# A change to a kernel

A Trainium2 kernel in Tile. Each change is traced through the code before it is run; then its result is given, and at the end why.

## The inputs

The reference program's inputs, by name, type and shape:

~~~text
x: float32 [2708, 512]
adj: int32 [2708, 2708]
L0_gnn_W_nb: float32 [512, 512]
L0_gnn_b_nb: float32 [512]
L0_gnn_W_line: float32 [512, 512]
L0_gnn_b_line: float32 [512]
L1_gnn_W_self: float32 [512, 512]
L1_gnn_b_self: float32 [512]
L1_gnn_W_nb: float32 [512, 512]
L1_gnn_b_nb: float32 [512]
L1_gnn_W_comb: float32 [1024, 512]
L1_gnn_b_comb: float32 [512]
L2_gnn_W: float32 [8, 512, 64]
L2_gnn_a: float32 [8, 128]
L3_gnn_W1: float32 [8, 512, 64]
L3_gnn_a1: float32 [8, 128]
L3_gnn_Wo: float32 [512, 512]
L3_gnn_ao: float32 [1024]
L3_gnn_lin1_w: float32 [512, 1024]
L3_gnn_lin1_b: float32 [1024]
L3_gnn_lin2_w: float32 [1024, 512]
L3_gnn_lin2_b: float32 [512]
~~~

## The kernel

This version passes the check below. Parts that the changes do not touch are left out, as marked.

~~~python
from contextlib import ExitStack, nullcontext
from itertools import chain
import concourse.bass as bass
import concourse.tile as tile
from concourse import mybir, bass_isa
from concourse.masks import make_identity
from concourse._compat import with_exitstack
F32 = mybir.dt.float32
F32R = mybir.dt.float32r
BF16 = mybir.dt.bfloat16
F8 = mybir.dt.float8e4
AF = mybir.ActivationFunctionType
OP = mybir.AluOpType
AX = mybir.AxisListType
PSUM = bass.MemoryType.PSUM
P = 128
D = 512
KD = D // P
EPS = 1e-5
ALPHA = 0.2
# ... lines 21 to 34 left out
):
    nc = tc.nc
    N = x.shape[0]
    NT = -(-N // P)
    FULL = N // P
    H, HO = l2_w.shape[0], l2_w.shape[2]
    HC = HO + 1
    FF = l3_lin1_w.shape[1]
    KF = FF // P
    def rows(t):
        return min(P, N - t * P)
    def bcast(vec, n):
        return bass.AP(tensor=vec.tensor, offset=vec.offset, ap=[[0, P], [1, n]])
    const = ctx.enter_context(tc.tile_pool(name="const", bufs=1))
    big = ctx.enter_context(tc.tile_pool(name="big", bufs=1))
    dram = ctx.enter_context(tc.tile_pool(name="dram", bufs=1, space=bass.MemoryType.DRAM))
    ident = const.tile([P, P], F32, name="ident")
    make_identity(nc, ident)
    identb = const.tile([P, P], BF16, name="identb")
    nc.vector.tensor_copy(identb, ident)
    G = 8
    ones = const.tile([P, P], F32, name="ones")
    nc.vector.memset(ones, 1.0)
    half = const.tile([P, 1], F32, name="half")
    nc.vector.memset(half, -0.5)
    iso = const.tile([P, NT], F32, name="iso")
    has = const.tile([P, NT], F32, name="has")
    rdeg = const.tile([P, NT], F32, name="rdeg")
    rkeep = const.tile([P, NT], F32, name="rkeep")
    dcol = const.tile([P, NT, H], F32, name="dcol")
    nc.vector.memset(dcol, 0.0)
    maskT = big.tile([P, NT, NT * P], F8, name="maskT")
    r0_dram = dram.tile([N, D], F32, name="r0_dram")
    x1_dram = dram.tile([N, D], F32, name="x1_dram")
    z1_dram = dram.tile([N, D], F32, name="z1_dram")
    x2_dram = dram.tile([N, D], F32, name="x2_dram")
# ... lines 71 to 76 stand in the diff
            if behind:
                tc.add_manual_dep(i, behind[0], mybir.DependencyInfo(
                    mybir.DependencyClass.NoSync, mybir.DependencyReason.DATA), reason="order")
            behind[:] = [i.name]
    def as_it_comes(ins):
        return ins
    def layer_norm(pool, y, n, dst, on_scalar=False):
        st = pool.tile([P, 6], F32, name="ln_st")
        nc.vector.bn_stats(st[:n], y)
        mv = pool.tile([P, 2], F32, name="ln_mv")
        nc.vector.bn_aggr(mv[:n], st[:n])
        rs = pool.tile([P, 1], F32, name="ln_rs")
        nc.vector.tensor_scalar(rs[:n], mv[:n, 1:2], EPS, None, op0=OP.add)
        nc.gpsimd.tensor_tensor(rs[:n], rs[:n], half[:n], OP.pow)
        if not on_scalar:
            nc.vector.tensor_scalar(dst, y, mv[:n, 0:1], rs[:n], op0=OP.subtract, op1=OP.mult)
            return
        nc.vector.scalar_tensor_tensor(mv[:n, 0:1], mv[:n, 0:1], -1.0, rs[:n], op0=OP.mult, op1=OP.mult)
        nc.scalar.activation(dst, y, AF.Identity, bias=mv[:n, 0:1], scale=rs[:n])
    def transposed(pool, psum, src, n, name, order=as_it_comes):
        ps = psum.tile([P, KD, P], F32, name="ps_tr")
        for k in range(KD):
            order(nc.tensor.transpose(ps[:, k, :n], src[:, k * P:(k + 1) * P], ident[:n, :n]))
        dst = pool.tile([P, KD, P], F32, name=name)
        nc.scalar.copy(dst[:, :, :n], ps[:, :, :n])
        return dst
    def transpose_weight(room, psum, dst, src):
        for ki in range(KD):
            wr = room[ki]
            nc.sync.dma_start(wr, src[ki * P:(ki + 1) * P, :])
            ps = psum.tile([P, KD, P], F32, name="ps_tr")
            for ko in range(KD):
                pe(nc.tensor.transpose(ps[:, ko, :], wr[:, ko * P:(ko + 1) * P], ident))
            nc.vector.tensor_copy(dst[:, :, ki * P:(ki + 1) * P], ps)
    fast = ctx.enter_context(ExitStack())
    ahead = fast.enter_context(tc.tile_pool(name="ahead", bufs=2))
    def weight_tile():
        return ahead.tile([P, KD, 2, D // 2 + H], F32, name="w", bufs=1)
# ... lines 115 to 125 left out
    def fetched(src, t, n, pool=ahead, name="rows", bufs=None):
        x_ = pool.tile([P, D], F32, name=name, bufs=bufs or (3 if pool is ahead else None))
        nc.sync.dma_start(x_[:n], src[t * P:t * P + n, :])
        return x_[:n]
# ... lines 130 to 139 left out
    wa = const.tile([P, 3, KD, 2, H], F32, name="wa")
    def leaky(dst, u):
        return nc.vector.scalar_tensor_tensor(dst, u, 0.01, u, op0=OP.mult, op1=OP.max)
    with ExitStack() as phase:
# ... lines 144 to 155 left out
        ps_tr = phase.enter_context(tc.tile_pool(name="ps_tr", bufs=2, space=PSUM))
        ps_mm = phase.enter_context(tc.tile_pool(name="ps_mm", bufs=1, space=PSUM))
        ps_a = phase.enter_context(tc.tile_pool(name="ps_a", bufs=4, space=PSUM))
        sums = lambda dtype=F32, shape=(P, D): ps_a.tile(list(shape), dtype, name="acc", tag="acc")
        sm = phase.enter_context(tc.tile_pool(name="l01", bufs=2))
        def bias(src):
            b = sm.tile([P, D], F32, name="bias", bufs=1)
            nc.scalar.dma_start(b, src)
            return b
        highs = {}
        def keep_y(t, n, pm):
            highs[t] = nc.scalar.copy(yH[:n, t, :], pm[:n])
# ... lines 168 to 173 stand in the diff
        HERE = NT - 8
        cuts = [(b, min(b + 4, NT)) for b in range(0, NT, 4)]
        cuts = cuts[-1:] + cuts[:-1]
        turns = [t for b in cuts for t in range(*b)]
        def load_mask(i, m):
            n = rows(turns[i])
            nc.gpsimd.dma_start(m[:n], adj[turns[i] * P:turns[i] * P + n, :], max_dma_last_dim=N * 2)
            return m
        def count(i, m):
            t, n = turns[i], rows(turns[i])
            nc.scalar.activation(m[:n], m[:n], AF.Sigmoid, bias=gate[:n], scale=STEP, accum_out=cnts[:n, t:t + 1])
        def place(i, m, places, part, of):
            n = rows(turns[i])
            c0, c1 = N * part // of, N * (part + 1) // of
            nc.vector.tensor_tensor_scan(places[:n, :c1 - c0], m[:n, c0:c1], over[:n].to_broadcast([n, c1 - c0]),
                                         places[:n, c0 - N * (part - 1) // of - 1:][:, :1] if part else -KEEP - 0.5,
                                         OP.add, OP.min)
            return nc.vector.tensor_mul(m[:n, c0:c1], m[:n, c0:c1], places[:n, :c1 - c0])
        def turn(i, m, psum, order=as_it_comes):
            t, n = turns[i], rows(turns[i])
            for g0 in range(0, NT, G):
                g1 = min(g0 + G, NT)
                ps = psum()
                for j in range(g0, g1):
                    w = rows(j)
                    order(nc.tensor.transpose(ps[:w, j - g0, :n], m[:n, j * P:j * P + w], identb[:n, :n]))
                parts = [(P, g0, min(g1, FULL))] + ([(rows(FULL), FULL, NT)] if g1 > FULL else [])
                for w, a, b in parts:
                    if a < b:
                        nc.scalar.activation(maskT[:w, a:b, t * P:t * P + n], ps[:w, a - g0:b - g0, :n], AF.Sign,
                                             saturate=False)
                yield
        def rows_of(src):
            return early(2, NT, lambda t: fetched(src, t, rows(t)))
        with ExitStack() as ph:
            st = ph.enter_context(tc.tile_pool(name="l0a", bufs=1))
            wnT, wlT = weight(), weight2
            room = [maskT[:, G + k, :4 * D].bitcast(F32) for k in range(2 * KD)]
            xs = rows_of(x)
            xTs = early(0, NT, lambda t, order=as_it_comes: transposed(ahead, ps_tr, xs(t), rows(t), "xT", order))
            transpose_weight(room[:KD], ps_tr, wnT, l0_w_nb)
            lows = {}
            for t in range(2):
                xT = xTs(t, order=pe)
                lows[t] = keep_y(t, P, product(xT, P, wnT, 0, pe))
            transpose_weight(room[KD:], ps_tr, wlT, l0_w_line)
            b_line = bias(bcast(l0_b_line, D))
            masks = early(1, HERE, lambda i: load_mask(i, st.tile([P, N], BF16, name="m", bufs=3)))
            masks(0)
            nc.gpsimd.memset(maskT[:, NT - 1, :], 0.0)
            nc.gpsimd.memset(maskT[:, :, N:], 0.0)
            counted = turned = 0
            for t in range(NT):
                n = rows(t)
                if t > 1:
                    lows[t] = keep_y(t, n, product(xTs(t, order=pe), n, wnT, 0, pe))
                xT = xTs(t)
                if t + 1 < NT:
                    xTs(t + 1, order=pe)
                while turned < counted - (t + 1 < NT):
                    for _ in turn(turned, masks(turned), lambda: sums(BF16, (P, G, P)), pe):
                        pass
                    turned += 1
                now = counted < min(HERE, -(-(t - 1) * HERE // (NT - 5)))
                if now:
                    m, places = masks(counted), st.tile([P, N // 2], BF16, name="places", bufs=1)
                    with tc.issue_after(highs[t].ins):
                        count(counted, m)
                    with tc.issue_after(lows[t].ins):
                        place(counted, m, places, 0, 2)
                pm = product(xT, n, wlT, 1, pe)
                u = sm.tile([P, D], F32, name="u")
                nc.vector.tensor_add(u[:n], pm[:n], b_line[:n])
                leaky(u[:n], u[:n])
                low = nc.vector.tensor_add(u[:n], u[:n], xs(t))
                nc.gpsimd.dma_start(r0_dram[t * P:t * P + n, :], u[:n])
                if now:
                    with tc.issue_after(low.ins):
                        place(counted, m, places, 1, 2)
                    counted += 1
        with ExitStack() as ph:
            st = ph.enter_context(tc.tile_pool(name="l0b", bufs=1))
            b_nb = bias(bcast(l0_b_nb, D))
            def kept(b, j):
                w = (b[1] - b[0]) * P
                kT = st.tile([P, 4 * P], F32R, name="kT", bufs=2)
                made = nc.scalar.activation(kT[:, :w], maskT[:, j, b[0] * P:b[0] * P + w], AF.Relu, scale=-1.0)
                return kT, made
            def other_masks():
                def room(i):
                    r = (ahead.tile([P, 2 * KD * (D + 2 * H)], BF16, name="w", tag="w", bufs=1) if i % 2 else
                         st.tile([P, 2 * KD * D], BF16, name="spare", tag="spare"))
                    m = r[:, :N]
                    load_mask(i, m)
                    return m, r[:, N:N + N // 4 + 1]
                got = {HERE: room(HERE)}
                for i in range(HERE, NT):
                    if i + 1 < NT:
                        got[i + 1] = room(i + 1)
                    m, places = got.pop(i)
# ... lines 274 to 284 left out
                    psum = (ps_mm.tile([P, G, P], BF16, name=f"pm{k % 2}") for k in range(3))
                    for _ in turn(i, m, lambda: next(psum)):
                        yield
                nc.vector.tensor_scalar(iso, cnts, 0.5, None, op0=OP.is_lt)
                nc.vector.tensor_scalar(rdeg, cnts, 1.0, None, op0=OP.max)
                nc.vector.reciprocal(rdeg, rdeg)
            def reciprocals(ts_):
                nc.vector.tensor_scalar(has[:, ts_], cnts[:, ts_], 0.5, None, op0=OP.is_gt)
                one = rkeep[:, ts_]
                nc.vector.tensor_scalar(one, cnts[:, ts_], KEEP, 1.0, op0=OP.min, op1=OP.max)
                nc.vector.reciprocal(one, one)
            def finish(ts_, us):
                for t in ts_:
                    n, u = rows(t), us[t]
                    r0 = fetched(r0_dram, t, n)
                    nc.vector.tensor_add(u[:n], u[:n], b_nb[:n])
                    leaky(u[:n], u[:n])
                    yield
                    nc.vector.scalar_tensor_tensor(u[:n], u[:n], has[:n, t:t + 1], r0, op0=OP.mult, op1=OP.add)
                    layer_norm(sm, u[:n], n, u[:n])
                    nc.gpsimd.dma_start(x1_dram[t * P:t * P + n, :], u[:n])
                    yield
            wnb, wself = [], weight2
            acc = sm.tile([P, D], F32, name="u")
            bias1 = sm.tile([P, D], F32, name="bias1", bufs=1)
            def weights1():
                spare = st.tile([P, KD, D], F32, name="spare", tag="spare")
                first = weight()
                nc.sync.dma_start(bias1, bcast(l1_b_comb, D))
                for i, (w_in, b_in, wc, dst) in enumerate(((l1_w_self, l1_b_self, first, wself),
                                                           (l1_w_nb, l1_b_nb, spare, None))):
# ... lines 316 to 321 left out
                    if dst is None:
                        dst = weight()
                        wnb.append(dst)
                    for m in range(KD):
                        xT = transposed(ahead, ps_tr, fetched(w_in, m, P), P, "xT")
                        yield
                        nc.scalar.copy(dst[:, m, :], product(xT, P, wc, 1))
                        if i == 0 and m == 0:
                            nc.vector.tensor_scalar(acc, wc[:, 0, :], bc[:, 0:1], None, op0=OP.mult)
                        else:
                            nc.vector.scalar_tensor_tensor(acc, wc[:, m, :], bc[:, m:m + 1], acc,
                                                           op0=OP.mult, op1=OP.add)
                        yield
                pm = ps_mm.tile([P, D], F32, name="pm1")
                nc.tensor.matmul(pm, ones, acc, start=True, stop=True)
                nc.vector.tensor_add(bias1, pm, bias1)
                yield
            def vectors():
                spare = st.tile([P, KD, D], F32, name="spare", tag="spare")
                steps = [(layer, i, k) for layer in range(len(atts)) for i in range(2) for k in range(KD)]
                def load(s):
                    layer, i, k = steps[s]
                    w_src, w_view, a_srcs, heads = atts[layer]
                    ab, wr = spare[:, s // KD % 2, :], spare[:, 2 + s % 2, :]
# ... lines 346 to 351 left out
                for s, (layer, i, k) in enumerate(steps):
# ... lines 353 to 355 left out
                    nc.vector.tensor_reduce(wa[:, layer, k, i, :heads],
                                            wr.rearrange("p (h o) -> p h o", h=heads), AX.X, OP.add)
                    yield
            todo, both = iter(()), chain(other_masks(), weights1(), vectors())
            kT, nxt_made = kept(cuts[0], 0)
            for i, b in enumerate(cuts):
                ts_ = range(*b)
                pa = {t: sums() for t in ts_}
                for j in range(NT):
                    if j + 1 < NT:
                        nxt, nxt_made = kept(b, j + 1)
                    elif i + 1 < len(cuts):
                        nxt, nxt_made = kept(cuts[i + 1], 0)
                    for t in ts_:
                        for y in (yH, yL):
                            nc.tensor.matmul(pa[t], kT[:, (t - b[0]) * P:(t - b[0] + 1) * P], y[:, j, :],
                                             start=(j == 0 and y is yH), stop=(j == NT - 1 and y is yL))
                    kT = nxt
                    if j % 3:
                        next(todo, None)
                    with tc.issue_after(nxt_made.ins):
                        next(both, None)
                with tc.issue_after(nxt_made.ins):
                    reciprocals(slice(*b))
                us = {}
                for t in ts_:
                    n = rows(t)
                    us[t] = st.tile([P, D], F32, name=f"u{t - b[0]}")
                    nc.scalar.activation(us[t][:n], pa[t][:n], AF.Copy, scale=rkeep[:n, t:t + 1])
# ... lines 385 to 387 left out
            xs = rows_of(x1_dram)
            xTs = early(0, NT, lambda t: transposed(ahead, ps_tr, xs(t), rows(t), "xT"))
            for t in range(NT):
                n = rows(t)
                xT = xTs(t)
                keep_y(t, n, product(xT, n, wnb[0], 0))
# ... lines 394 to 396 left out
                pm = product(xT, n, wself, 1)
                u = sm.tile([P, D], F32, name="u")
                nc.vector.tensor_add(u[:n], pm[:n], bias1[:n])
                nc.gpsimd.dma_start(z1_dram[t * P:t * P + n, :], u[:n])
                next(todo, None)
        with ExitStack() as ph:
            st = ph.enter_context(tc.tile_pool(name="l1b", bufs=2))
            for t in range(NT):
                n = rows(t)
                x1 = fetched(x1_dram, t, n, st, "x1")
                z1 = fetched(z1_dram, t, n, st, "z1")
                pa = sums()
                for g0 in range(0, NT, G):
                    g1 = min(g0 + G, NT)
                    mf = st.tile([P, G, P], F32R, name="mf")
                    nc.scalar.copy(mf[:, :g1 - g0, :], maskT[:, g0:g1, t * P:(t + 1) * P])
                    for j in range(g0, g1):
                        for y in (yH, yL):
                            nc.tensor.matmul(pa, mf[:, j - g0, :], y[:, j, :],
                                             start=(j == 0 and y is yH), stop=(j == NT - 1 and y is yL))
                u = sm.tile([P, D], F32, name="u")
                nc.vector.scalar_tensor_tensor(u[:n], pa[:n], rdeg[:n, t:t + 1], z1, op0=OP.mult, op1=OP.add)
                nc.vector.scalar_tensor_tensor(u[:n], u[:n], 0.0, x1, op0=OP.max, op1=OP.add)
                layer_norm(sm, u[:n], n, u[:n])
                nc.gpsimd.dma_start(x2_dram[t * P:t * P + n, :], u[:n])
    late = fast.enter_context(tc.tile_pool(name="late", bufs=1))
    R2 = late.tile([P, NT, D], F32, name="R2")
    nc.gpsimd.memset(R2[:, NT - 1, :], 0.0)
    vcol = late.tile([P, NT + 2, H], F32, name="vcol")
    bcol = late.tile([P, NT, H], F32, name="bcol")
    parts_m = late.tile([P, NT, H, 3], BF16, name="parts_m")
    parts_c = late.tile([P, NT, H, 12], BF16, name="parts_c")
    for c in (parts_m, parts_c):
        nc.gpsimd.memset(c, 0.0)
    pairs_c = parts_c.rearrange("p t (q k) c -> p t q k c", k=2)
    pick_m = late.tile([P, 4, H], F32, name="pick_m")
    pick_c = late.tile([P, 4, 2, 2], F32, name="pick_c")
    for g in range(4):
        rows_m = ident[:, 32 * g:32 * g + 3 * H].rearrange("p (h i) -> p h i", i=3)
# ... lines 436 to 443 stand in the diff
    for c in (ucol, ecol, vcol, bcol):
        nc.gpsimd.memset(c, 0.0)
    rcs = late.tile([P, 2, H, 12], F32, name="rcs")
    okc = const.tile([P, 4], F32, name="okc")
    nc.vector.tensor_scalar(rdeg, iso, 0.0, None, op0=OP.is_equal, op1=OP.add, accum_out=okc[:, 3:4])
    expected = float(P * NT * (2 * H + 2))
    def split(pool, dst, src):
        rest = pool.tile([P, NT, H], F32, name="rest", bufs=1)[:, :src.shape[1], :src.shape[2]]
# ... lines 452 to 456 left out
    def project(name, source, layer, v_dram, cuts, turned=None, first=None):
        w_src, w_view, _, heads = atts[layer]
# ... lines 459 to 462 left out
                src = (w_src[4 * a:4 * a + 4, k * P:(k + 1) * P, :].rearrange("h p o -> p h o") if heads > 1 else
                       w_src[k * P:(k + 1) * P, a * D // 2:(a + 1) * D // 2].rearrange("p (h o) -> p h o", h=1))
                nc.scalar.dma_start(w[:, k, a, :D // 2].rearrange("p (h o) -> p h o", h=hh), src)
        nc.gpsimd.tensor_copy(w[:, :, :, D // 2:D // 2 + heads], wa[:, layer, :, :, :heads])
        with ExitStack() as ph:
            sm = ph.enter_context(tc.tile_pool(name=f"{name}_s", bufs=2))
            ps_tr = ph.enter_context(tc.tile_pool(name=f"{name}_ptr", bufs=2, space=PSUM))
            ps_v, ps_mm = (ph.enter_context(tc.tile_pool(name=f"{name}_{k}", bufs=2, space=PSUM))
                           for k in (("pv", "pmm") if first else ("pmm", "pv")))
            if not first:
                ps_v, ps_mm = ps_mm, ps_v
            width = max(z - a for a, z in cuts) * P
            xs = early(1, NT, lambda t: source(sm, t, rows(t)))
            xTs = early(0, NT, lambda t: transposed(ahead, ps_tr, xs(t), rows(t), "xT"))
            if turned:
                cuts_ = [(t, t + 1) for t in range(3)] + [(t, min(t + 2, NT)) for t in range(3, NT, 2)]
                parts = early(2, len(cuts_), lambda i: ready[i] if i in ready else turned(sm, *cuts_[i]))
                xTs = lambda t: parts(t if t < 3 else (t - 3) // 2 + 3)[:, :, ((t - 3) % 2 if t > 2 else 0) * P:][:, :, :P]
            vrows, bs, scaled = {}, {}, {}
            def keep_v(t):
                n = rows(t)
                a, z = next(c for c in cuts if c[0] <= t < c[1])
                if t == a:
                    vrows[a] = sm.tile([heads, width], F32, name="vrow", bufs=1)
                vrow = vrows[a]
                ps = ps_v.tile([P, P], F32, name="ps_v")
                nc.tensor.transpose(ps[:heads, :n], bs[t][:n, :heads], ident[:n, :n])
                nc.scalar.activation(vrow[:, (t - a) * P:(t - a) * P + n], ps[:heads, :n], AF.Exp, scale=ALPHA - 1.0)
                if t == z - 1:
                    cols = slice(a * P, a * P + (z - 1 - a) * P + n)
                    nc.sync.dma_start(v_dram[:, cols], vrow[:, :cols.stop - cols.start])
            for t in range(NT):
                n = rows(t)
                xT = xTs(t)
                if t + 1 < NT:
                    xTs(t + 1)
                pm = [ps_mm.tile([P, D // 2 + H], F32, name=f"pm{a}") for a in range(2)]
                twice = heads > 1 and t == LAST
                if twice:
                    nc.gpsimd.memset(xT[:, :, n:TWIN], 0.0)
                    nc.gpsimd.tensor_copy(xT[:, :, TWIN:TWIN + n], xT[:, :, :n])
                elif t == LAST:
                    nc.gpsimd.memset(R2[TWIN:2 * TWIN, LAST, :], 0.0)
                m = TWIN + n if twice else n
                for k in range(KD):
                    for a in range(2):
                        nc.tensor.matmul(pm[a][:m, :D // 2 + heads], xT[:, k, :m], w[:, k, a, :D // 2 + heads],
# ... lines 510 to 513 left out
                nc.vector.tensor_copy(d, pm[1][:n, D // 2:D // 2 + heads])
                b = bs[t] = sm.tile([P, H], F32, name="b")
                nc.vector.tensor_scalar(b[:n, :heads], pm[0][:n, D // 2:D // 2 + heads], -RANGE, RANGE,
                                        op0=OP.max, op1=OP.min)
                if twice:
                    for k in range(2):
                        at = slice(k * TWIN, k * TWIN + n)
                        d2 = pm[1][at, D // 2 + k:D // 2 + heads:2]
                        nc.scalar.activation(ecol[at, t, k::2], d2, AF.Exp, scale=ALPHA)
                        for i in range(2):
                            nc.scalar.activation(ucol[at, t, i::2], d2, AF.Exp, scale=1.0 - ALPHA)
                        for a in range(2):
                            view = lambda y: y.rearrange("p (h k o) -> p h k o", k=2, o=HO)[:, :, k]
                            nc.vector.tensor_mul(view(R2[at, t, a * D // 2:(a + 1) * D // 2]), view(pm[a][at, :D // 2]),
                                                 ecol[at, t, a * hh + k:(a + 1) * hh:2, None].to_broadcast([n, hh // 2, HO]))
                else:
                    nc.scalar.activation(ecol[:n, t, :heads], d, AF.Exp, scale=ALPHA)
                    nc.scalar.activation(ucol[:n, t, :heads], d, AF.Exp, scale=1.0 - ALPHA)
                with tc.issue_after(scaled[t - 1].ins) if first and t else nullcontext():
                    made = first(t) if first else None
                for a in range(0 if twice else 2):
                    to, src = R2[:n, t, a * D // 2:(a + 1) * D // 2], pm[a][:n, :D // 2]
                    if heads > 1:
                        with tc.issue_after(made.ins) if made else nullcontext():
                            scaled[t] = nc.vector.tensor_mul(to.rearrange("p (h o) -> p h o", h=hh),
                                                             src.rearrange("p (h o) -> p h o", h=hh),
                                                             ecol[:n, t, a * hh:(a + 1) * hh, None].to_broadcast([n, hh, HO]))
                    else:
                        scaled[t] = nc.scalar.activation(to, src, AF.Copy, scale=ecol[:n, t, 0:1])
                if heads > 1:
                    nc.scalar.activation(vcol[:n, t, :], b[:n, :], AF.Exp, scale=ALPHA - 1.0)
                    nc.gpsimd.tensor_scalar(bcol[:m, t, :], ucol[:m, t, :], -STEP * (1.0 + 2.0 ** -22), None,
                                            op0=OP.mult)
                a, z = next(c for c in cuts if c[0] <= t < c[1])
# ... lines 548 to 560 left out
            nc.vector.tensor_scalar(sq, sq, RANGE * RANGE, None, op0=OP.is_le, op1=OP.add,
                                    accum_out=okc[:, layer:layer + 1])
            return scaled
    class Weights:
        def __init__(self, stack, name, blocks, v_dram):
            self.blocks, self.v_dram = blocks, v_dram
            self.W = max(self.width(b) for b in range(len(blocks)))
            self.pool = stack.enter_context(tc.tile_pool(name=f"{name}_att", bufs=2))
        def width(self, b):
            return sum(rows(t) for t in range(*self.blocks[b]))
        def load(self, b, h):
            c0, w = self.blocks[b][0] * P, self.width(b)
            v = self.pool.tile([P, self.W], F32, name="v_bc", bufs=3 if self.W > 512 else 2)
            nc.sync.dma_start(v[:, :w], self.v_dram[h, c0:c0 + w].partition_broadcast(P))
            return v
        def weights(self, b, h, j, v):
            c0, w = self.blocks[b][0] * P, self.width(b)
# ... lines 578 to 581 left out
        def load_both(self, b, h0):
            c0, w = self.blocks[b][0] * P, self.width(b)
            v = weight_tile().rearrange("p k a c -> p (k a c)")
            for h, a, z in ((h0, 0, TWIN), (h0 + 1, TWIN, P)):
                nc.sync.dma_start(v[a:z, :w], self.v_dram[h, c0:c0 + w].partition_broadcast(z - a))
# ... lines 587 to 602 left out
    cuts = [-((-NT * i) // nb) for i in range(nb + 1)]
# ... lines 604 to 607 left out
    def heads_attention(name, att, as_rows, meanwhile={}):
        with ExitStack() as ph:
            ps_o = ph.enter_context(tc.tile_pool(name=f"{name}_po", bufs=4, space=PSUM))
            ps_d = ph.enter_context(tc.tile_pool(name=f"{name}_pd", bufs=1, space=PSUM))
            ps_t = ph.enter_context(tc.tile_pool(name=f"{name}_pt", bufs=2, space=PSUM))
            sm = ph.enter_context(tc.tile_pool(name=f"{name}_sm", bufs=2))
# ... lines 614 to 625 left out
            def folded(dT, pick):
                m = pick.shape[1]
                ps = ps_t.tile([P, 512], F32, name="ps_t")
# ... lines 629 to 631 left out
            def masks(b, p):
                c00 = att.blocks[b][0] * P
                got = {}
# ... lines 635 to 644 left out
                    nc.vector.tensor_copy(rcs[:, b].rearrange("p h (g t) -> p t g h", g=4), got["ps"])
# ... lines 646 to 652 left out
            def finish(b, h0, p, pair, oT, last):
                t0, t1 = att.blocks[b]
                nt = t1 - t0
                feats, w = slice(h0 * HO, (h0 + 2) * HO), att.width(b)
                got = {}
# ... lines 658 to 663 left out
                def divide():
                    sums, r = got["sums"], rcs[:, b, h0:h0 + 2, :]
                    rc = sm.tile([P, 2, 12], F32, name="rc")
                    by = rc.rearrange("p k (g t) -> p t g k", g=4)
                    nc.vector.tensor_mul(by, sums[:, :, :, :, 1],
                                         vcol[:, t0:t0 + 12, h0:h0 + 2].rearrange("p (g t) k -> p t g k", g=4))
                    nc.vector.tensor_add(by, by, sums[:, :, :, :, 0])
                    nc.vector.tensor_add(rc, rc, r)
                    nc.vector.tensor_scalar(rc, rc, 1e-30, None, op0=OP.max)
                    nc.vector.reciprocal(r, rc)
                def turn(a0):
                    ps = got[a0] = ps_t.tile([P, 512], F32, name="ps_t").rearrange("p (t c) -> p t c", c=P)
                    for t in range(a0, min(a0 + 4, nt)):
                        n = rows(t0 + t)
                        pe(nc.tensor.transpose(ps[:n, t - a0, :], oT[:, a0 // 4, (t - a0) * P:(t - a0) * P + n], ident))
                def store(a0):
                    a1, full, ps = min(a0 + 4, nt), min(t1, FULL) - t0, got[a0]
                    o = (att.pool.tile([P, att.W], F32, name="e", bufs=5)[:, :KD * P].rearrange("p (t c) -> p t c", t=KD)
                         if last else ahead.tile([P, KD, P], F32, name="xT"))
                    for n, a, z in [(P, a0, min(a1, full)), (rows(NT - 1), max(a0, full), a1)]:
                        if a >= z:
                            continue
                        nc.scalar.copy(o[:n, a - a0:z - a0], ps[:n, a - a0:z - a0])
                        r0 = (t0 + a) * P
                        rows_ = o_dram[r0:r0 + (z - a - 1) * P + n, feats]
# ... lines 689 to 692 left out
                def spread():
                    ps = ps_t.tile([P, 512], F32, name="ps_t")
                    pe(nc.tensor.transpose(ps[:12 * H, :P], rcs[:, b].rearrange("p h t -> p (h t)"), ident))
                    r = late.tile([P, D], F32, name="spare", bufs=2)[:12 * H, :P]
                    nc.scalar.copy(r, ps[:12 * H, :P])
# ... lines 698 to 711 left out
            order = [*range(10), LAST, *range(10, LAST)]
            for r, (b, h0) in enumerate(runs):
                w = att.width(b)
# ... lines 715 to 722 left out
                for i_, j in enumerate(order):
                    if j == LAST:
# ... lines 725 to 743 left out
                for i, (c0, c1) in enumerate(parts):
                    nc.scalar.copy(oT[:, i, :c1 - c0], po[i][:, :c1 - c0])
# ... lines 746 to 753 left out
            for j in sorted(todo):
                for step in todo[j]:
                    step()
    def elu(pool, dst, src, n, w):
        e = pool.tile([P, D], F32, name="spare", bufs=2)
        nc.vector.tensor_scalar(e[:n, :w], src, 0.0, None, op0=OP.min)
        nc.scalar.activation(e[:n, :w], e[:n, :w], AF.Exp)
        nc.vector.tensor_scalar(dst, src, 0.0, None, op0=OP.max)
        nc.vector.scalar_tensor_tensor(dst, e[:n, :w], -1.0, dst, op0=OP.add, op1=OP.add)
    def plain(sm, t, n):
        return fetched(x2_dram, t, n)
    def summed(sm, t, n):
        o, x2 = fetched(o_dram, t, n), fetched(x2_dram, t, n, late, "spare", 2)
        b = next(i for i, (a, z) in enumerate(blocks) if a <= t < z)
        by_head = o.rearrange("p (h c) -> p h c", h=H)
        nc.vector.tensor_mul(by_head, by_head, rcs[:n, b, :, t - blocks[b][0], None].to_broadcast([n, H, HO]))
        nc.vector.tensor_add(o, o, x2)
        layer_norm(late, o, n, o, on_scalar=True)
        nc.gpsimd.dma_start(x3_dram[t * P:t * P + n, :], o)
        return o
    loads, ready = [], {}
    def elu_turned(sm, t0, t1):
        if t0 < 3:
            o = ahead.tile([P, D], F32, name="rows", bufs=3).rearrange("p (k n) -> p k n", k=KD)
            rc = (ahead.tile([P, KD, P], F32, name="xT") if t0 < 2 else
                  late.tile([P, D], F32, name="spare", bufs=2).rearrange("p (k n) -> p k n", k=KD))
        else:
            o = lin[:, -KD * 1024:].rearrange("p (i k n) -> p i k n", i=4, k=KD)[:, t0 // 2 % 4]
            rc = sm.tile([P, KD, 2 * P], F32, name="rc2")
        for b, (a, z) in enumerate(blocks):
            c0, c1 = max(a, t0), min(z, t1)
            if c0 < c1:
                w = sum(rows(t) for t in range(c0, c1))
                to, cols = slice((c0 - t0) * P, (c0 - t0) * P + w), slice((c0 - a) * P, (c0 - a) * P + w)
                with tc.issue_after(loads[-1].ins) if loads else nullcontext():
                    loads.append(nc.sync.dma_start(
                        o[:, :, to], oT_dram[b].rearrange("(k p) n -> p k n", p=P)[:, :, cols]))
                for q in range(2):
                    with tc.issue_after(loads[-1].ins):
                        loads.append(nc.sync.dma_start(
                            rc[HO * q:HO * q + HO, :, to],
                            rc_dram[b].rearrange("(k q) n -> q k n", q=2)[q, :, cols].partition_broadcast(HO)))
        w = sum(rows(t) for t in range(t0, t1))
        nc.vector.tensor_mul(o[:, :, :w], o[:, :, :w], rc[:, :, :w])
        nc.scalar.activation(rc[:, :, :w], o[:, :, :w], AF.Exp)
        nc.vector.tensor_scalar(rc[:, :, :w], rc[:, :, :w], 1.0, -1.0, op0=OP.min, op1=OP.add)
        nc.vector.scalar_tensor_tensor(o[:, :, :w], o[:, :, :w], 0.0, rc[:, :, :w], op0=OP.max, op1=OP.add)
        return o
    class Last:
        def __init__(self, ph, tag, flat, pool=None):
            self.ps_l = ph.enter_context(tc.tile_pool(name=f"{tag}ps_l4", bufs=3 if pool else 2, space=PSUM))
            self.sm = sm = ph.enter_context(tc.tile_pool(name=f"{tag}sm4", bufs=2))
            self.pool = pool
            ends = (0, KD * FF, KD * FF + KF * D, KD * FF + KF * D + KD * 512)
            self.lin1, self.lin2, self.hT = (flat[:, a:b].rearrange("p (k f) -> p k f", k=k)
                                             for a, b, k in zip(ends[:-1], ends[1:], (KD, KF, KD)))
            self.b1 = sm.tile([P, KF], F32, name="b1", bufs=1)
            self.b2 = sm.tile([P, D], F32, name="b2", bufs=1)
        def load(self, behind=None):
            with tc.issue_after(behind.ins) if behind else nullcontext():
                nc.gpsimd.dma_start(self.lin1, l3_lin1_w.rearrange("(k p) f -> p k f", p=P))
                nc.gpsimd.dma_start(self.lin2, l3_lin2_w.rearrange("(k p) f -> p k f", p=P))
# ... lines 816 to 818 left out
        def finish(self, sums, den, w, t0, t1):
            sm, hT = self.sm, self.hT
            rc = sm.tile([P, 512], F32, name="rc", bufs=1)
            nc.vector.reciprocal(rc[:, :w], den)
            for k in range(KD):
                nc.vector.tensor_mul(hT[:, k, :w], sums[k], rc[:, :w])
# ... lines 825 to 827 left out
            for c0 in range(t0, t1, 2):
                yield from self.mlp(c0, min(c0 + 2, t1), hT[:, :, (c0 - t0) * P:])
        def mlp(self, t0, t1, h):
            sm = self.sm
            w = sum(rows(t) for t in range(t0, t1))
            if self.pool:
                gT = weight().rearrange("p k (f n) -> p (k f) n", n=2 * P)
            else:
                gT = sm.tile([P, KF, 2 * P], F32, name="gT", bufs=1)
            x3s = {}
            for t in range(t0, t1):
                n = rows(t)
                x3s[t] = fetched(x3_dram, t, n, self.pool or sm)
                nc.gpsimd.tensor_add(x3s[t], x3s[t], self.b2[:n])
            for f in range(KF):
                pl = self.ps_l.tile([P, 512], F32, name="pl")
                for k in range(KD):
                    nc.tensor.matmul(pl[:, :w], self.lin1[:, k, f * P:(f + 1) * P], h[:, k, :w],
                                     start=(k == 0), stop=(k == KD - 1))
# ... lines 847 to 864 stand in the diff
        ps_n = ph.enter_context(tc.tile_pool(name="ps_n4", bufs=1, space=PSUM))
        ps_d = ph.enter_context(tc.tile_pool(name="ps_d4", bufs=1, space=PSUM))
        todo = iter(())
        for b, (t0, t1) in enumerate(quads):
            w = att.width(b)
            v = att.load(b, 0)
            pn = [ps_n.tile([P, 512], F32, name=f"pn{k}") for k in range(KD)]
            acc = last.sm.tile([P, 512], F32, name="acc")
            for j in range(NT):
# ... lines 874 to 879 left out
                else:
                    nc.vector.scalar_tensor_tensor(acc[:, :w], e[:, :w], ecol[:, j, 0:1], acc[:, :w],
                                                   op0=OP.mult, op1=OP.add)
                if b == 1 and j == 4:
                    last.take = nc.values_load(bad[0:1, 0:1], min_val=0, max_val=1)
                if 1 < j and (b + 1 < len(quads) or j < 16):
                    next(todo, None)
# ... lines 887 to 889 left out
            sums = [last.hT[:, k, :w] for k in range(KD)]
            for k in range(KD):
                if k % 2:
                    nc.vector.tensor_copy(sums[k], pn[k][:, :w])
                else:
                    nc.scalar.copy(sums[k], pn[k][:, :w])
            den = ps_d.tile([P, 512], F32, name="den")
            nc.tensor.matmul(den[:, :w], ones, acc[:, :w], start=True, stop=True)
            left, todo = todo, last.finish(sums, den[:, :w], w, t0, t1)
            if b + 1 == len(quads):
                next(todo)
                next(todo)
# ... lines 902 to 905 left out
    vd = [dram.tile([heads, N], F32, name=f"v_dram{i}") for i, heads in enumerate((H, H, 1))]
# ... lines 907 to 914 left out
    lin = ph4.enter_context(tc.tile_pool(name="lin", bufs=1)).tile([P, KD * FF + KF * D + KD * 512], F32, name="lin")
    scaled = project("p4", None, 2, vd[2], quads, elu_turned)
    bad = const.tile([1, 1], mybir.dt.int32, name="bad")
    with tc.tile_pool(name="okp", bufs=1, space=PSUM) as pp, tc.tile_pool(name="oks", bufs=1) as sp:
# ... lines 919 to 921 left out
        nc.vector.tensor_reduce(good, pk[0:1, :], AX.X, OP.add)
        nc.vector.tensor_scalar(bad, good, expected, None, op0=OP.not_equal)
    last = Last(ph4, "", lin, ahead)
    last.load(scaled[12])
    last_attention(ph4, att, last)
    fast.close()
    def general(ctx):
# ... lines 929 to 941 left out
        with tc.tile_pool(name="gmask", bufs=2) as lp, tc.tile_pool(name="gps_tb", bufs=2, space=PSUM) as ps_tb:
            for t in range(NT):
                n = rows(t)
                nc.sync.dma_start(xa[:n, t, :], x2_dram[t * P:t * P + n, :])
                m = lp.tile([P, N], BF16, name="m")
                nc.gpsimd.dma_start(m[:n], adj[t * P:t * P + n, :], max_dma_last_dim=N * 2)
                nc.vector.tensor_scalar(m[:n], m[:n], 0.0, iso[:n, t:t + 1], op0=OP.is_gt, op1=OP.max)
                nc.vector.tensor_scalar(m[:n], m[:n], 1.0 - NO, NO, op0=OP.mult, op1=OP.add)
                for j in range(NT):
                    w = rows(j)
                    ps = ps_tb.tile([P, P], BF16, name="ps_tb")
                    nc.tensor.transpose(ps[:w, :n], m[:n, j * P:j * P + w], identb[:n, :n])
                    nc.vector.tensor_copy(maskT[:w, j, t * P:t * P + n], ps[:w, :n], saturate=False)
        def norm_and_keep(sm, t, n):
            layer_norm(sm, xa[:n, t, :], n, xa[:n, t, :])
            nc.scalar.dma_start(x3_dram[t * P:t * P + n, :], xa[:n, t, :])
        def elu_before(sm, t, n):
            elu(sm, xa[:n, t, :], xa[:n, t, :], n, D)
        def project(name, before, w_src, w_view, a_srcs, heads):
            o = D // heads
            with ExitStack() as ph:
                wp = ph.enter_context(tc.tile_pool(name=f"g{name}_w", bufs=1))
                sm = ph.enter_context(tc.tile_pool(name=f"g{name}_s", bufs=3))
                ps_tr = ph.enter_context(tc.tile_pool(name=f"g{name}_ptr", bufs=2, space=PSUM))
                ps_mm = ph.enter_context(tc.tile_pool(name=f"g{name}_pmm", bufs=2, space=PSUM))
# ... lines 967 to 975 left out
                for t in range(NT):
                    n = rows(t)
                    before(sm, t, n)
                    xT = transposed(sm, ps_tr, xa[:n, t, :], n, "xT")
                    pm = ps_mm.tile([P, D], F32, name="pm")
# ... lines 981 to 999 left out
        class Attention:
# ... lines 1001 to 1007 left out
            def width(self, b):
                return sum(rows(t) for t in range(*self.blocks[b]))
            def row_max(self, b, h):
                t0, t1 = self.blocks[b]
                w = self.width(b)
                cols = slice(t0 * P, t0 * P + w)
# ... lines 1014 to 1020 left out
                for c0 in range(t0, t1, 4):
                    c1 = min(c0 + 4, t1)
                    ps = self.ps_t.tile([P, 4, P], F32, name="ps_t")
# ... lines 1024 to 1032 left out
            def ahead(self, b, h):
# ... lines 1034 to 1038 left out
            def shifts(self, b):
                t0, t1 = self.blocks[b]
# ... lines 1041 to 1060 left out
                for c0 in range(0, nt, 4):
                    c1 = min(c0 + 4, nt)
                    ps = self.ps_t.tile([P, 4, P], F32, name="ps_t")
# ... lines 1064 to 1069 left out
            def load_shifts(self, b, h):
                t0, _ = self.blocks[b]
# ... lines 1072 to 1076 left out
            def weights(self, b, h, j, bc):
                t0, _ = self.blocks[b]
# ... lines 1079 to 1087 left out
        def heads_attention(name, add):
            with ExitStack() as ph:
                ps_t = ph.enter_context(tc.tile_pool(name=f"g{name}_pt", bufs=2, space=PSUM))
                ps_o = ph.enter_context(tc.tile_pool(name=f"g{name}_po", bufs=2, space=PSUM))
                sm = ph.enter_context(tc.tile_pool(name=f"g{name}_sm", bufs=2))
                nb = 3
                cuts = [(NT * i) // nb for i in range(nb + 1)]
                att = Attention(ph, name, H, list(zip(cuts[:-1], cuts[1:])), ps_t)
                def main(b, h, bc, meanwhile):
                    t0, t1 = att.blocks[b]
# ... lines 1098 to 1112 left out
                    for c0 in range(t0, t1, 4):
                        c1 = min(c0 + 4, t1)
                        ps = ps_t.tile([P, 4, P], F32, name="ps_t")
# ... lines 1116 to 1119 left out
                        for n, a, e_ in ((P, c0, min(c1, FULL)), (rows(NT - 1), max(c0, FULL), c1)):
# ... lines 1121 to 1124 left out
                            rc = sm.tile([P, 4, 1], F32, name="rc")
# ... lines 1126 to 1148 left out
        with ExitStack() as ph:
            ps_t = ph.enter_context(tc.tile_pool(name="gps_t4", bufs=1, space=PSUM))
# ... lines 1151 to 1181 left out
_OUTS = [((2708, 512), "float32")]
def kernel(**inputs):
# ... lines 1184 to 1200 left out
    got = tuple(r.results[0][f"out_{i}_dram"] for i in range(len(_OUTS)))
    return got[0]
~~~

## The check

Each version is built for the chip and then run in the instruction-level simulator with its race detector on. The run must end, and the outputs must be finite and agree with the reference within bounds. A version can fail by a data race, a semaphore race, a deadlock, NaN or inf, wrong values, a read of memory that it has not written, or a refusal by the build. The simulator fills memory that was never written with NaN and refuses most reads of bytes that still belong to an earlier tile. Tile gives a tile its slot at its first write; tiles of one tag take their slots in the order in which the code first writes them, while other ready work may be reordered; a deadlock over slots is found when the kernel is built.

## Change 1, to the kernel above

~~~diff
--- before.py
+++ after.py
@@ -71,6 +71,10 @@
     x3_dram = dram.tile([N, D], F32, name="x3_dram")
     o_dram = dram.tile([N, D], F32, name="o_dram")
     oT_dram, rc_dram = [], []
+    few = N - (NT - 1) * P
+    groups4 = const.tile([P, 32], F32, name="groups4")
+    nc.vector.tensor_reduce(groups4, ident.rearrange("p (g n) -> p n g", g=4), AX.X, OP.add)
+    assert few <= 32
     behind = []
     def pe(ins):
         for i in ins.ins if isinstance(ins.ins, tuple) else (ins.ins,):
@@ -168,6 +172,15 @@
             return nc.vector.tensor_sub(yL[:n, t, :], pm[:n], yH[:n, t, :].bitcast(F32))
         def product(xT, n, w, which, order=as_it_comes):
             pm = ps_mm.tile([P, D], F32, name=f"pm{which}")
+            if n == few and order is as_it_comes:
+                nc.gpsimd.memset(xT[:, :, n:32], 0.0)
+                for k in range(KD):
+                    nc.tensor.matmul(pm[32 * k:32 * k + 32], xT[:, k, :32], w[:, k, :], start=True, stop=True)
+                u = sm.tile([P, D], F32, name="u")
+                nc.scalar.copy(u, pm)
+                pm = sums()
+                nc.tensor.matmul(pm[:few], groups4[:, :few], u, start=True, stop=True)
+                return pm
             for k in range(KD):
                 order(nc.tensor.matmul(pm[:n], xT[:, k, :n], w[:, k, :], start=(k == 0), stop=(k == KD - 1)))
             return pm
@@ -436,8 +449,7 @@
         rows_c = ident[:, 32 * g:32 * g + 12].rearrange("p (k q i) -> p k q i", k=2, q=2)
         nc.vector.tensor_reduce(pick_m[:, g], rows_m, AX.X, OP.add)
         nc.vector.tensor_reduce(pick_c[:, g], rows_c, AX.X, OP.add)
-    LAST, TWIN, few = NT - 1, 32, rows(NT - 1)
-    assert few <= TWIN
+    LAST, TWIN = NT - 1, 32
     nc.sync.dma_start(maskT[TWIN:TWIN + few, LAST, :N], maskT[:few, LAST, :N])
     ucol = late.tile([P, NT, H], F32, name="ucol")
     ecol = late.tile([P, NT, H], F32, name="ecol")
@@ -847,18 +859,33 @@
                 nc.scalar.activation(gT[:, f, :w], pl[:, :w], AF.Relu, bias=self.b1[:, f:f + 1])
                 if f % 2:
                     yield
-            for t in range(t0, t1):
+            def end(t, n, pl):
+                y = (self.pool or sm).tile([P, D], F32, name="xT")
+                nc.vector.tensor_add(y[:n], pl[:n], x3s[t])
+                layer_norm(sm, y[:n], n, y[:n])
+                (nc.sync if t1 == NT else nc.gpsimd).dma_start(out[t * P:t * P + n, :], y[:n])
+            held = None
+            for t in sorted(range(t0, t1), key=rows):
                 n = rows(t)
                 pl = self.ps_l.tile([P, 512], F32, name="pl")
+                if n == few and self.pool:
+                    for f in range(KF):
+                        g = 32 * (f % 4)
+                        nc.tensor.matmul(pl[g:g + n], gT[:, f, (t - t0) * P:(t - t0) * P + n], self.lin2[:, f, :],
+                                         start=(f < 4), stop=(f >= KF - 4))
+                    held = t, n, self.pool.tile([P, D], F32, name="xT")
+                    nc.scalar.copy(held[2], pl)
+                    continue
                 for f in range(KF):
                     nc.tensor.matmul(pl[:n], gT[:, f, (t - t0) * P:(t - t0) * P + n], self.lin2[:, f, :],
                                      start=(f == 0), stop=(f == KF - 1))
                     if f == KF // 2 - 1:
+                        if held:
+                            got = self.ps_l.tile([P, 512], F32, name="pl")
+                            nc.tensor.matmul(got[:few], groups4[:, :few], held[2], start=True, stop=True)
+                            end(*held[:2], got)
                         yield
-                y = (self.pool or sm).tile([P, D], F32, name="xT")
-                nc.vector.tensor_add(y[:n], pl[:n], x3s[t])
-                layer_norm(sm, y[:n], n, y[:n])
-                (nc.sync if t1 == NT else nc.gpsimd).dma_start(out[t * P:t * P + n, :], y[:n])
+                end(t, n, pl)
                 yield
     quads = [(t, min(t + 4, NT)) for t in range(0, NT, 4)]
     def last_attention(ph, att, last):
~~~

### Trace

1. Hunks in the diff's order.
   - Hunk 1: `few = N - (NT - 1) * P` moves up. `groups4` is a new const tile of [P, 32] F32, filled by one VectorE reduce over `ident`, with an assert after it.
   - Hunk 2: `product` gets a branch for `n == few` without an ordering callback. It touches `xT[:, :, n:32]`, one bank `pm{which}` by quadrants, an `sm` tile of tag `u`, and an `acc` bank from `sums()`.
   - Hunk 3: the old definition of `few` and its assert go; `LAST` and `TWIN` stay.
   - Hunk 4: in `mlp`, the tail becomes `end`, the tiles are sorted by row count, and the short tile accumulates in four quadrants of a `pl` bank. That bank is copied to an `xT` tile of `ahead`, then folded into a further `pl` bank.

2. Numbers. `_OUTS` gives N = 2708, so NT = 22, FULL = 21 and `few` = 2708 - 2688 = 20. This equals `rows(21)`, so hunk 3 leaves the value as it was, and 20 <= 32 holds. `LAST, TWIN = NT - 1, 32` is still defined before `nc.sync.dma_start(maskT[TWIN:TWIN + few, ...` uses it.

3. `groups4`. The view "p (g n) -> p n g" with g = 4 is [128, 32, 4], and the reduce over X gives [128, 32]. Entry (p, n) is 1 where p % 32 == n and 0 elsewhere. `make_identity(nc, ident)` fills the source earlier. The size is 128 bytes per partition, too small to need a space sum. The first 20 columns are all zero on rows with p % 32 >= 20, a fact needed below.

4. Which calls reach the new branch of `product`? In l0a at t = 21, both calls, with `wnT` and with `wlT`, pass `pe` and take the old path. In the x1 loop both calls at t = 21 take it. `weights1` passes P = 128 and does not.

5. Are all bytes of `xT[:, k, :32]` written? `transposed` writes `dst[:, :, :n]`, columns 0 to 19. `nc.gpsimd.memset(xT[:, :, n:32], 0.0)` writes 20 to 31. This is SBUF, which GpSimd may write, and Tile orders the memset before the matmuls that read it. In the x1 loop the second call writes the same zeros again, ordered after the first call's reads.

6. Is each quadrant of `pm` complete? The outputs are `pm[0:32]`, `pm[32:64]`, `pm[64:96]` and `pm[96:128]`, each 512 columns of F32, one 2 KiB bank. Each is a lone matmul with start and stop. The Trainium skill, page "PSUM — Partial Sum Buffer", states that such a start clears bits only over the bank in the quadrants written. So no group disturbs another, and column tiles on disjoint partitions may share a bank. `nc.scalar.copy(u, pm)` then reads 128 written partitions. The second matmul sums rows m, m + 32, m + 64 and m + 96, the four partial products for k = 0 to 3. The arithmetic is right.

7. Can the slots of the branch stall?
   - `u` has 2 slots. At t = 21 of the x1 loop the tiles come in the order u(20), a `u` from each of the two `product` calls, u(21); each earlier one is released by a DMA or a matmul already in the code.
   - `sums()` has 4 slots. By the end of l0a its `while` loop has emitted every `turn` of l0a, whose banks ScalarE empties. In the x1 loop the `pa` banks have been copied to `us`.
   - In the second phase `acc` holds a `u` slot, but its last reader in `weights1` does not depend on the new tile. The lines 385 to 387 and 394 to 396 are left out.
   No cycle appears in the printed lines.

8. Now `mlp`. `gT` is [P, KF, 256]; `weight()` is defined in left-out lines, and the view "p k (f n) -> p (k f) n" with a row of 512 would make KF = 8. For c0 = 0 to 18 all rows are equal, and the stable sort keeps the order. For c0 = 20 the order is 21, then 20. For t = 21, `n == few and self.pool` holds, since `Last(ph4, "", lin, ahead)` passes a pool.

9. Does the accumulation itself stand? With KF = 8, f = 0 to 3 start quadrants 0, 32, 64 and 96, and f = 4 to 7 finish them. Four groups are open in one bank, each in its own quadrant. The same skill page calls groups in different quadrants of one bank independent, so the partial sums are right.

10. Which partitions do those matmuls write? The output is `pl[g:g + n]` with n = 20: partitions 0-19, 32-51, 64-83 and 96-115. The stationary operand `gT[:, f, (t - t0) * P:(t - t0) * P + n]` has 20 columns, unlike the 32 columns of `product`. The PSUM page adds that the inactive partitions of a written quadrant keep their data untouched. Partitions 20-31, 52-63, 84-95 and 116-127 of this `pl` tile are therefore never written.

11. Who reads them? `nc.scalar.copy(held[2], pl)` takes the whole tile, 128 partitions by 512 columns, so it includes 48 partitions that this tile never wrote. Does any line fill them first? Between `pl = self.ps_l.tile(...)` and the copy stand only the matmuls; no memset of `pl` is there. The pool has 3 slots, and the f loop and the earlier quads have cycled `pl` through them many times, so the bytes belong to an earlier `pl` tile.

12. Would the value matter? By step 3 the zero rows of `groups4` multiply exactly those partitions, so finite leftovers would vanish from the sum. That does not rescue the check: it refuses the read itself when bytes still belong to an earlier tile. 0 times NaN would still be NaN.

13. The remaining places. `got` is a third `pl` tile after pl(21) and pl(20): three slots suffice, and pl(21) is freed by the copy. The `xT` tag of `ahead` has two slots: held, y(21), then y(20) after the fold has read held. `got[:few]` is written, and `end` reads `pl[:n]` with n = 20. `general` prints no pool for its use, so that path is not settled here.

14. Weighing. The `product` branch fills its pad columns and writes full quadrants. The `mlp` branch writes 20 of every 32 partitions and then copies all 128, on every schedule, in the last pair of tiles. The forecast is a refused read of another tile's leftover PSUM data at `nc.scalar.copy(held[2], pl)`. The remaining doubt is whether that refusal distinguishes partitions within a bank.

Verdict before the run: it reads memory that it has not written, or goes out of bounds (chance of passing: 14 in 100).

### Result

The version read memory that it had not written, or went out of bounds.

~~~text
RuntimeError: Attempt to read data for psum tensor pl_18911 (id: 749) accessed memory that's potentially conflicting with
  - pl_18836 (line 870, id: 740)
  - pl_18893 (line 855, id: 746)
~~~

## Trying a fix

Step 11 found this fault: pl_18911 is the short tile's `pl`, and `nc.scalar.copy(held[2], pl)` meets bytes of pl_18893 (line 855, the f loop) and pl_18836 (line 870, the t loop). Zeroed pad columns in `gT` let 32-column matmuls write every partition, as in `product`.

~~~diff
--- before.py
+++ after.py
@@ -870,7 +870,8 @@
                 pl = self.ps_l.tile([P, 512], F32, name="pl")
                 if n == few and self.pool:
+                    nc.gpsimd.memset(gT[:, :, (t - t0) * P + n:(t - t0) * P + 32], 0.0)
                     for f in range(KF):
                         g = 32 * (f % 4)
-                        nc.tensor.matmul(pl[g:g + n], gT[:, f, (t - t0) * P:(t - t0) * P + n], self.lin2[:, f, :],
+                        nc.tensor.matmul(pl[g:g + 32], gT[:, f, (t - t0) * P:(t - t0) * P + 32], self.lin2[:, f, :],
                                          start=(f < 4), stop=(f >= KF - 4))
                     held = t, n, self.pool.tile([P, D], F32, name="xT")
~~~

With t0 = 20 the memset fills columns 148 to 159 of each `gT` row, inside its 256, and the Relu writes end at 148. Four 32-row outputs then cover all 128 partitions, so the copy reads only its own bytes. No tile or slot is added. The remaining risk is the fold after the copy, which the refusal may have hidden, and the left-out `weight()`, likely a plain F32 view. Chance of passing: 87 in 100.

The patched version passed the check.

The run confirms that with 32-column operands the copy of `pl` and the fold after it pass; the patched version was not run on a chip. The patch cures the fault: the bytes are now written, and the four-quadrant split stays. The short tile's matmuls now also wait for a GpSimd memset. `product` already pads its columns. The forecast's view of `weight()` is a guess at left-out lines.

## Why change 1 failed

The rule is the check's own: most reads of bytes that still belong to an earlier tile are refused, and this copy's read was one of them. A full-bank copy therefore needs all 32 partitions of each quadrant written, and 4 × 12 = 48 were not. Before the change the tail wrote `pl[:n]` and read `pl[:n]`, so it asked for no other row.

On a chip (not run) the Trainium skill's PSUM page leaves inactive partitions with their old data. `groups4[:, :few]` is zero on those rows, so finite leftovers vanish. By the code only the checker objects; a NaN or infinity left there would spoil the sum.

The trace in hindsight. The forecast before the first run was right. Steps 10 and 11 decided it, and both hold. Step 7's order of `u` tiles fits the x1 loop only: there both `product` calls at t = 21 make a `u` tile (step 4), so two of them stand between u(20) and u(21); each is released by its fold matmul.

The first result settles the closing doubt of step 14: the refusal does see unwritten partitions inside a bank that was otherwise written. Step 12's leftover-data reading is confirmed by the two older `pl` tiles named; its fresh-bank NaN case did not arise. The patched version's pass shows that no second fault stood behind the copy.

Step 8's view of `weight()` rests on a guess, and step 7's slot reasoning partly on left-out lines; step 13 leaves `general` open. The fault needs none of these.

To carry over. When a matmul is split over column quadrants and the whole bank is copied out, check that every partition the copy reads has been written for that tile, by outputs that cover all 32 partitions of their quadrants or by a fill, or copy only the written rows; zero weights in a later fold do not make the unwritten rows readable.
